# A change to a kernel

A Trainium2 kernel in Tile for eight cores. Each change is traced through the code before it is run; then its result is given, and at the end why.

## The inputs

From the reference program:

~~~python
kernel_name = 'mk_flamingo_gated_d2_seqx_r8_74ca0c'
~~~

The reference program's inputs, by name, type and shape, before any split over the cores:

~~~text
x: bfloat16 [128, 64, 128]
ctx_1024: bfloat16 [128, 64, 128]
g_xattn: bfloat16 [2]
g_ffn: bfloat16 [2]
L0_xattn_Wq: bfloat16 [128, 128]
L0_xattn_bq: bfloat16 [128]
L0_xattn_Wk: bfloat16 [128, 128]
L0_xattn_bk: bfloat16 [128]
L0_xattn_Wv: bfloat16 [128, 128]
L0_xattn_bv: bfloat16 [128]
L0_xattn_Wo: bfloat16 [128, 128]
L0_xattn_bo: bfloat16 [128]
L0_ffn_W1: bfloat16 [8, 128, 512]
L0_ffn_b1: bfloat16 [8, 512]
L0_ffn_W2: bfloat16 [8, 512, 128]
L0_ffn_b2: bfloat16 [8, 128]
L1_xattn_W_vk: bfloat16 [128, 128]
L1_xattn_b_vk: bfloat16 [128]
L1_xattn_W_lk: bfloat16 [128, 128]
L1_xattn_b_lk: bfloat16 [128]
L1_xattn_W_vv: bfloat16 [128, 128]
L1_xattn_b_vv: bfloat16 [128]
L1_xattn_W_lv: bfloat16 [128, 128]
L1_xattn_b_lv: bfloat16 [128]
L1_ffn_gate_w: bfloat16 [8, 128]
L1_ffn_gate_bias: bfloat16 [8]
L1_ffn_w1: bfloat16 [8, 128, 128]
L1_ffn_w3: bfloat16 [8, 128, 128]
L1_ffn_w2: bfloat16 [8, 128, 128]
L1_ffn_sw1: bfloat16 [256, 128]
L1_ffn_sw3: bfloat16 [256, 128]
L1_ffn_sw2: bfloat16 [128, 256]
~~~

## The kernel

This version passes the check below. Parts that the changes do not touch are left out, as marked.

~~~python
import re
import numpy as np
import concourse.tile as tile
from concourse import bass, mybir
from concourse.libnrt import PhysicalAddress, logical_to_physical_core_id
from concourse.kernels.custom_comms.operand import get_peer_info
from concourse.masks import make_identity
BF = mybir.dt.bfloat16
F16 = mybir.dt.float16
F32 = mybir.dt.float32
ACT = mybir.ActivationFunctionType
ALU = mybir.AluOpType
AX = mybir.AxisListType
ET = mybir.EngineType
NG = 4
T = 2
NE = 8
NX = NE + 2
NTH = 42
def input_shard_spec():
    s = (("core_a", "core_b", "hbm"), None, None)
    return {"x": s, "ctx_1024": s}
class Plan:
    def __init__(self, caps):
        self.ops, self.tiles, self.caps, self.acc = [], {}, caps, {}
    def tile(self, name, make, tag=None):
        self.tiles[name] = dict(make=make, tag=tag, users=[])
    def op(self, engs, fn, r=(), w=(), uses=(), lat=0.15, bias=0.0, key=None, table=None):
        if isinstance(engs, tuple):
            engs = [engs]
        o = dict(id=len(self.ops), engs=engs, fn=fn, deps={}, lat=lat, bias=bias, key=key, tiles=[], table=table, name=(list(w) + [""])[0])
        for n in r:
            a = self.acc.setdefault(n, ([], []))
            for p in a[0]:
                o["deps"][p["id"]] = p
        for n in w:
            a = self.acc.setdefault(n, ([], []))
            for p in a[0] + a[1]:
                o["deps"][p["id"]] = p
        for n in r:
            self.acc[n][1].append(o)
        for n in w:
            self.acc[n][0].append(o)
        for n in sorted(set(r) | set(w) | set(uses)):
            if n in self.tiles:
                o["tiles"].append(n)
                self.tiles[n]["users"].append(o)
        self.ops.append(o)
        return o
    def order(self):
        names = {"P": "PE", "A": "ACT", "V": "DVE", "G": "Pool", "S": "SP"}
        out = []
        for item in ORDER.split():
            i, e, where, fill = re.match(r"(\d+)([A-Z])([ca]?)(\d*)$", item).groups()
            o = self.ops[int(i)]
            o["eng"], o["where"], o["fill"] = names[e], where, int(fill or 0)
            assert o["eng"] in [e for e, _ in o["engs"]]
            out.append(o)
        assert len(out) == len(self.ops)
        return out
    def emit(self, order):
        env = {}
        for o in order:
            for n in o["tiles"]:
                if n not in env:
                    env[n] = self.tiles[n]["make"]()
                    if o["where"] == "" and "spare" in self.tiles[n]:
                        self.fill(self.tiles[n]["spare"](env[n]), o["fill"])
            if o["where"] == "c":
                self.fill(env["clk"][:], o["fill"])
            elif o["where"] == "a":
                self.fill(self.room, o["fill"], False)
            o["fn"](env, o["eng"])
    def fill(self, v, count, first=True):
        for _ in range(count):
            self.filler(v, first)
def kernel(tc, ins, outs):
    nc = tc.nc
    out = outs[0][:, :, :]
    ins = {k: v[(slice(None),) * len(v.shape)] for k, v in ins.items()}
    V, G, S_, PE = nc.vector, nc.gpsimd, nc.scalar, nc.tensor
    with (
        nc.allow_low_precision("16-bit operands, fp32 accumulation"),
        tc.sbuf_pool(name="const", bufs=1) as cp,
        tc.sbuf_pool(name="work", bufs=2) as wp,
        tc.psum_pool(name="ps", bufs=2) as pp,
        tc.tile_pool(name="scr", bufs=1, space=bass.MemoryType.DRAM) as dp,
    ):
        caps = {"mm": 2, "att": 2, "z": 3, "acc": 1,
                "P1": 3, "P2": 3, "MB": 2, "xe": 2, "Ym": 2, "GB": 2, "xgt": 2, "h": 6, "qkv": 4,
                "si": 3, "h3s": 2, "hh": 6, "hg": 3}
        plan = Plan(caps)
        cur = [None]
        def op(engs, fn, r=(), w=(), **k):
            o = plan.op(engs, fn, r, w, **k)
            o["group"] = cur[0]
            return o
        def wtile(shape, name, dt=BF):
            return cp.tile(shape, dt, name=name)
        def psum(name, tag, shape, dt=F32):
            n = 1
            for d in shape[1:]:
                n *= d
            n = n if dt == F32 else n // 2
            kept = {}
            def make():
                full = kept["full"] = pp.tile([128, 512], F32, name=tag, tag=tag, bufs=caps[tag])
                v = full[:, 0:n] if dt == F32 else full[:, 0:n].bitcast(dt)
                if len(shape) == 3:
                    v = v.rearrange("p (a b) -> p a b", a=shape[1])
                elif len(shape) == 4:
                    v = v.rearrange("p (a b c) -> p a b c", a=shape[1], b=shape[2])
                return v
            plan.tile(name, make, tag)
            plan.tiles[name]["spare"] = lambda v: kept["full"][:, 384:512]
        def sbuf(name, tag, shape, dt):
            bufs = caps.get(tag, NG)
            plan.tile(name, lambda: wp.tile(shape, dt, name=tag, tag=tag, bufs=bufs), tag if tag in caps else None)
        def mm(o, lhsT, rhs, start=True, stop=True):
            return PE.matmul(o, lhsT=lhsT, rhs=rhs, start=start, stop=stop, skip_group_check=True)
        def evac(o, i, e):
            if e == "ACT":
                S_.activation(o, i, ACT.Copy)
            else:
                V.tensor_copy(o, i)
        def dual(n, extra=0.0):
            return [("ACT", n * 0.833e-3 + 0.052 + extra), ("DVE", n * 1.042e-3 + 0.065)]
        def pe(cols):
            return ("PE", cols * 0.514e-3 + 0.004)
        def products(part, heads):
            return [("DVE", 0.065 + heads * 0.0667)] + ([("Pool", 0.05 + heads * 0.265)] if part else [])
        xr = ins["x"].flatten_outer_dims().rearrange("(n p) c -> p n c", p=128)
        cr = ins["ctx_1024"].flatten_outer_dims().rearrange("(n p) c -> p n c", p=128)
        xall = wtile([128, T * NG, 128], "xall")
        call = wtile([128, T * NG, 128], "call")
        nat = wtile([128, 8, 128], "nat")
        names = ["L0_xattn_Wq", "L0_xattn_Wk", "L0_xattn_Wv", "L0_xattn_Wo",
                 "L1_xattn_W_vk", "L1_xattn_W_lk", "L1_xattn_W_vv", "L1_xattn_W_lv"]
        bcol = wtile([128, 2], "bcol")
        wx = wtile([128, 3, 128], "wx", F16)
        brow = wtile([1, 4, 128], "brow")
        gts = wtile([128, 4], "gts")
        bob = wtile([128, 2, 128], "bob")
        for i in range(2):
            plan.tile(f"W1raw{i}", lambda: wp.tile([128, NE // 2, 512], BF, name="xgt", tag="xgt", bufs=caps["xgt"]), "xgt")
        for n, tag in (("w1", "GB"), ("w3", "GB"), ("w2", "Ym")):
            plan.tile(n, lambda tag=tag: wp.tile([128, NX, 128], BF, name=tag, tag=tag, bufs=caps[tag]), tag)
        W1 = wtile([128, NE, 512], "W1", F16)
        W2 = wtile([128, NE, 4, 128], "W2")
        b2p = wtile([128, T, 128], "b2p")
        gwn = wtile([128, 128], "gwn")
        gbias = wtile([128, NE], "gbias")
        ident = wtile([128, 128], "ident")
        id16 = wtile([128, 128], "id16", F16)
        sel = wtile([128, 16, 128], "sel", F16)
        mhalf = wtile([128, T], "mhalf", F32)
        A = wtile([128, 128], "A")
        ind = wtile([128, 128], "ind")
        neg = wtile([128, 128], "neg")
        thr = wtile([128, T, NTH], "thr", F32)
        Mpad = [wtile([128, 128], f"Mpad{g}", F16) for g in range(NG)]
        Gpad = [wtile([128, 128], f"Gpad{g}", F16) for g in range(NG)]
        land = nc.dram_tensor("land", [8, T * NG, 128, 128], BF)[:, :, :, :]
        tg = wtile([128, 4], "tg", F32)
        natc = wtile([128, 3, 128], "natc", F16)
        wkvT = wtile([128, 2, 128], "wkvT")
        woT = wtile([128, 128], "woT")
        Mf = wtile([128, 128], "Mf")
        wb = wtile([128, 1], "wb", F32)
        wvvT = wtile([128, 2, 128], "wvvT", F16)
        gwT = wtile([128, 128], "gwT")
        wT = {n: wtile([128, NX, 128], n) for n in ("w1T", "w3T", "w2T")}
        def const_ops():
            make_identity(nc, ident[:])
            G.tensor_copy(id16[:], ident[:])
            G.memset(mhalf[:], -0.5)
        BIG = 1.0e30
        HEADS = [(0, SPLIT), (SPLIT, 16)]
        loads = []
        issue = [0.0, 0.0]
        def dload(dst, src, name, kb, wide=True):
            i = issue[0]
            issue[0] = max(i, loads[-8] if len(loads) >= 8 else 0.0) + 0.38
            issue[1] = max(issue[0] + 0.65, issue[1]) + kb / (338.0 if wide else 180.0)
            loads.append(issue[1] + 0.95)
            o = op(("SP", issue[0] - i), lambda env, e: nc.sync.dma_start(out=dst(env) if callable(dst) else dst, in_=src),
                   w=[name], uses=[name[:2]], lat=loads[-1] - issue[0], key=-1000 + i)
            o["kind"] = ""
        op(("Pool", 0.9), lambda env, e: const_ops(), w=["ident", "id16"], key=-10)
        def fn(env, e):
            one = wp.tile([128, 1], F32, name="one")
            V.memset(one[:], 0.0)
            S_.activation(one[:], one[:], ACT.Exp)
        op(("ACT", 1.5), fn, w=["warm"], key=-10)
        clk = wtile([128, 128], "clk", F16)
        op(("DVE", 0.1), lambda env, e: V.memset(clk[:], 0.5), w=["clkw"], key=-900)["kind"] = ""
        psum("clk", "z", [128, 128])
        op(("PE", 3.0), lambda env, e: [mm(env["clk"][:], clk[:], clk[:]) for _ in range(28)], r=["clkw"], w=["clk"], key=-900)["kind"] = ""
        op(("DVE", 0.2), lambda env, e: V.memzero(wx[:]), w=["wx"], key=-10)
        op(("DVE", 0.3), lambda env, e: (V.memzero(b2p[:]), V.memzero(gwn[:])), w=["b2p0", "b2p1", "gwn"], key=-9)
        dload(xall[:, 0:T, :], xr[:, 0:T, :], "x0", 64, False)
        dload(nat[:, 0, :], ins[names[0]], "nat0", 32, False)
        dload(call[:, 0:T, :], cr[:, 0:T, :], "c0", 64, False)
        dload(nat[:, 1, :], ins[names[1]], "nat1", 32, False)
        for i, n in enumerate(["bq", "bk", "bv"]):
            dload(brow[:, i, :], ins["L0_xattn_" + n].unsqueeze(0), f"brow0{i}", 1)
        dload(nat[:, 2, :], ins[names[2]], "nat2", 32, False)
        dload(nat[:, 3, :], ins[names[3]], "nat3", 32, False)
        dload(xall[:, T:, :], xr[:, T:, :], "x1", 192, False)
        dload(call[:, T:, :], cr[:, T:, :], "c1", 192, False)
        dload(gts[:, 0:2], ins["g_xattn"].partition_broadcast(128), "gts0", 10)
        dload(gts[:, 2:4], ins["g_ffn"].partition_broadcast(128), "gts1", 10)
        dload(bob[:, 0, :], ins["L0_xattn_bo"].partition_broadcast(128), "bob0", 32, False)
        for i in range(2):
            dload(lambda env, i=i: env[f"W1raw{i}"][:], ins["L0_ffn_W1"][4 * i:4 * i + 4].rearrange("e c f -> c e f"), f"W1raw{i}", 512)
        for t in range(T):
            dload(b2p[t:2 * NE:2, t, :], ins["L0_ffn_b2"], f"b2p{t}", 2)
        for i in range(4, 8):
            dload(nat[:, i, :], ins[names[i]], f"nat{i}", 32, False)
        dload(bcol[:, 0:1], ins["L1_xattn_b_lk"].unsqueeze(1), "bcol0", 10)
        dload(bcol[:, 1:2], ins["L1_xattn_b_vk"].unsqueeze(1), "bcol1", 10)
        dload(brow[:, 3, :], ins["L1_xattn_b_vv"].unsqueeze(0), "brow3", 1)
        dload(bob[:, 1, :], ins["L1_xattn_b_lv"].partition_broadcast(128), "bob1", 32, False)
        dload(gwn[0:8, :], ins["L1_ffn_gate_w"], "gwn", 2)
        dload(gbias[:], ins["L1_ffn_gate_bias"].partition_broadcast(128), "gbias", 10)
        dload(W2[:], ins["L0_ffn_W2"].rearrange("e (k p) o -> p e k o", p=128), "W2", 1024, False)
        for n in ("w1", "w3"):
            dload(lambda env, n=n: env[n][:, 0:NE, :], ins["L1_ffn_" + n].rearrange("e i d -> i e d"), n, 256, False)
            dload(lambda env, n=n: env[n][:, NE:, :], ins["L1_ffn_s" + n].rearrange("(s i) d -> i s d", i=128), n + "s", 64, False)
        dload(lambda env: env["w2"][:, 0:NE, :], ins["L1_ffn_w2"].rearrange("e d i -> d e i"), "w2", 256, False)
        dload(lambda env: env["w2"][:, NE:, :], ins["L1_ffn_sw2"].rearrange("d (s i) -> d s i", i=128), "w2s", 64, False)
        def center(i, j, key):
            def fn(env, e):
                c0 = wp.tile([128, 1], F32, name="c0")
                V.tensor_copy(c0[:], nat[:, i, 0:1])
                V.tensor_scalar(natc[:, j, :], nat[:, i, :], c0[:], None, op0=ALU.subtract)
            op(("DVE", 0.4), fn, r=[f"nat{i}"], w=[f"natc{j}"], key=key)
        center(0, 0, -5)
        for nm_, lst in (("ptq", [0, 1]), ("ptv", [2, 3])):
            psum(nm_, "mm", [128, 4, 128], BF)
            def fn(env, e, nm_=nm_, lst=lst):
                for i in lst:
                    if i == 0:
                        PE.transpose(env[nm_][:, i % 2, :].bitcast(F16), natc[:, 0, :], id16[:])
                    else:
                        PE.transpose(env[nm_][:, i % 2, :], nat[:, i, :], ident[:])
            op(("PE", 0.22), fn, r=["natc0", "ident", "id16"] + [f"nat{i}" for i in lst], w=[nm_], key=-4)
        def fn(env, e):
            evac(wx[:, 0, :], env["ptq"][:, 0, :].bitcast(F16), e)
            evac(wkvT[:, 0, :], env["ptq"][:, 1, :], e)
        op([("DVE", 0.4), ("ACT", 0.33)], fn, r=["ptq"], w=["wx", "wkvT"], key=-4)
        def fn(env, e):
            V.tensor_copy(wx[0:1, 0:2, :], brow[:, 0:2, :])
            V.tensor_copy(wx[0:1, 2, :].rearrange("p (d e) -> p e d", d=8), brow[:, 2, :].rearrange("p (e d) -> p e d", d=8))
        op(("DVE", 0.3), fn, r=["brow00", "brow01", "brow02"], w=["wx"], key=-4)
        def fn(env, e):
            evac(wkvT[:, 1, :].rearrange("p (d e) -> p e d", d=8), env["ptv"][:, 0, :].rearrange("p (e d) -> p e d", d=8), e)
            evac(woT[:], env["ptv"][:, 1, :], e)
        op([("DVE", 0.4), ("ACT", 0.33)], fn, r=["ptv"], w=["wkvT", "woT"], key=-4)
        def fn(env, e):
            S_.activation(tg[:], gts[:], ACT.Tanh)
        op(("ACT", 0.1), fn, r=["gts0", "gts1"], w=["tg"], key=-1)
        def fn(env, e):
            V.tensor_scalar(tg[:, 2:3], tg[:, 2:3], 0.5, None, op0=ALU.mult)
            V.tensor_scalar(bob[:, 0, :], bob[:, 0, :], tg[:, 0:1], None, op0=ALU.mult)
        op(("DVE", 0.25), fn, r=["bob0"], w=["tg", "bob0"], key=-1)
        def fn(env, e):
            V.tensor_copy(A[:], ident[:])
            V.memset(A[0:1, :], -1.0)
            V.memset(A[0:1, 0:1], 0.0)
        op(("DVE", 0.35), fn, r=["ident"], w=["A"], key=0)
# ... lines 272 to 277 left out
        def fn(env, e):
            for j in range(NTH):
                k = j - 17
                v = float(k) if k >= 1 else float(np.nextafter(np.float32(k - 1), np.float32(1e9)))
                G.memset(thr[:, :, j:j + 1], v)
# ... lines 283 to 285 left out
        def fn(env, e):
            V.memzero(ind[:])
            V.memset(ind[0:1, 0:64], 1.0)
            V.memset(ind[32:33, 64:128], 1.0)
            V.memzero(neg[:])
            V.memset(neg[0:1, 64:128], -BIG)
            V.memset(neg[32:33, 0:64], -BIG)
# ... lines 293 to 299 left out
        def fn(env, e):
            pf = env["pf"]
            mm(pf[:, 0:128], nat[:, 5, :], natc[:, 1, :])
            mm(pf[:, 128:129], natc[:, 1, :], bcol[:, 0:1])
            mm(pf[:, 129:130], nat[:, 5, :], bcol[:, 1:2])
        op(("PE", 0.2), fn, r=["nat5", "natc1", "bcol0", "bcol1"], w=["pf"], key=16)
        def fn(env, e):
            pf = env["pf"]
            V.tensor_scalar(Mf[:], pf[:, 0:128], sc, None, op0=ALU.mult)
            V.tensor_scalar(Mf[:, 0:1], pf[:, 129:130], sc, None, op0=ALU.mult)
            V.tensor_scalar(wb[:], pf[:, 128:129], sc, None, op0=ALU.mult)
# ... lines 311 to 314 left out
        def fn(env, e):
            PE.transpose(env["ptx"][:, 0, :].bitcast(F16), natc[:, 2, :], id16[:])
            PE.transpose(env["ptx"][:, 1, :], nat[:, 7, :], ident[:])
        op(("PE", 0.15), fn, r=["natc2", "nat7", "ident", "id16"], w=["ptx"], key=17)
        def fn(env, e):
            V.tensor_copy(wvvT[:, 0, :], env["ptx"][:, 0, :].bitcast(F16))
            V.tensor_copy(wvvT[0:1, 0, :], brow[:, 3, :])
            V.tensor_copy(wvvT[:, 1, :], env["ptx"][:, 1, :])
# ... lines 323 to 329 left out
                def fn(env, e, a=a, b=b, pn=pn, sn=sn, cnt=cnt):
                    for j in range(a, b):
                        PE.transpose(env[pn][:, j - a, :], env[sn][:, j, :] if cnt > 1 else gwn[:], ident[:])
# ... lines 333 to 342 left out
            def stats(env, e):
                for t in range(T):
                    V.bn_stats(env[n + "st"][:, t, :], xin(env, t))
            op(("DVE", 0.41), stats, r=[xname], w=[n + "st"], lat=0.1)
            def aggr(env, e):
                for t in range(T):
                    V.bn_aggr(env[n + "mv"][:, t, :], env[n + "st"][:, t, :])
# ... lines 350 to 361 left out
                def norm(env, e, t=t):
                    rs, o, i = env[n + "rs"], env[n + "xn"][:, t, c:], xin(env, t)[:, c:]
                    if e == "ACT":
                        S_.activation(o, i, ACT.Identity, bias=rs[:, 1, t:t + 1], scale=rs[:, 0, t:t + 1])
                    else:
                        V.tensor_scalar(o, i, env[n + "mv"][:, t, 0:1], rs[:, 0, t:t + 1], op0=ALU.subtract, op1=ALU.mult)
                op([("ACT", 0.39), ("DVE", 0.25)], norm, r=[n + "rs", n + "rb", n + "mv", xname, n + "xn"], w=[f"{n}xn{t}"], bias=0.3)
        def flip(n, srcs, src, dst, tag, dt=F16, uses=()):
            psum(n + dst + "p", "mm", [128, T, 128], dt)
            sbuf(n + dst, tag, [128, T, 128], dt)
            def fn(env, e):
                for t in range(T):
                    PE.transpose(env[n + dst + "p"][:, t, :], src(env, t), (ident if dt == BF else id16)[:])
            op(pe(256), fn, r=srcs + ["ident", "id16"], w=[n + dst + "p"], uses=uses)
            op(dual(256), lambda env, e: evac(env[n + dst][:], env[n + dst + "p"][:], e), r=[n + dst + "p"], w=[n + dst])
        def attn0(g):
# ... lines 378 to 387 left out
            for t in range(T):
# ... lines 389 to 391 left out
                def fn(env, e, t=t, m=m):
                    pq = env[m + "pq"]
                    mm(pq[:], env[n + "xnT"][:, t, :], wx[:].rearrange("p a b -> p (a b)"), True, False)
                    mm(pq[:, 128:384], env[f"g{g}_ctxT"][:, t, :], wkvT[:].rearrange("p a b -> p (a b)"), False, True)
                op(pe(640), fn, r=[n + "xnT", f"g{g}_ctxT", "wx", "wkvT"], w=[m + "pq"], uses=["clk"] if g == 0 else [])
                op(dual(384), lambda env, e, m=m: evac(env[m + "qkv"][:], env[m + "pq"][:], e), r=[m + "pq"], w=[m + "qkv"])
                sbuf(m + "P1", "P1", [128, 256, 8], F16)
                for part, (a, b) in enumerate(HEADS):
                    def fn(env, e, m=m, a=a, b=b):
                        qkv = env[m + "qkv"]
                        q = qkv[:, 8 * a:8 * b].rearrange("p (h d) -> p h d", d=8).unsqueeze(2).to_broadcast([128, b - a, 16, 8])
                        k = qkv[:, 128:256].rearrange("p (e d) -> p e d", d=8).unsqueeze(1).to_broadcast([128, b - a, 16, 8])
                        (V if e == "DVE" else G).tensor_tensor(
                            env[m + "P1"][:, 16 * a:16 * b, :].rearrange("p (h e) d -> p h e d", e=16), q, k, op=ALU.mult)
# ... lines 406 to 411 left out
                        def fn(env, e, m=m, a=a, b=b):
                            P1 = env[m + "P1"][:, 16 * a:16 * b]
                            (V if e == "DVE" else G).tensor_tensor(P1[:, :, 0:4], P1[:, :, 0:4], P1[:, :, 4:8], op=ALU.add)
                        op([("DVE", 0.335), ("Pool", 1.1)], fn, r=[m + "P10"] + ([m + "P11"] if part else []),
                           w=[f"{m}P4{part}"], uses=[m + "P1"])
                def fn(env, e, m=m, n_=n_):
                    for d in range(n_):
                        mm(env[m + "S"][:], id16[:], env[m + "P1"][:, :, d], d == 0, d == n_ - 1)
# ... lines 420 to 424 left out
                op(pe(256), lambda env, e, m=m: mm(env[m + "S"][:].rearrange("p (h e) -> p h e", e=16), ident[:],
                                                  env[m + "nmx"][:].unsqueeze(2).to_broadcast([128, 16, 16]), False, True),
                   r=[m + "nmx"], w=[m + "S"])
                sbuf(m + "P2", "P2", [128, 16, 9, 16], F16)
# ... lines 429 to 432 left out
                    def fn(env, e, m=m, a=a, b=b):
                        P2 = env[m + "P2"][:, a:b]
                        w_ = P2[:, :, 8, :].unsqueeze(2).to_broadcast([128, b - a, 8, 16])
                        v = env[m + "qkv"][:, 256:384].rearrange("p (d e) -> p d e", e=16).unsqueeze(1).to_broadcast([128, b - a, 8, 16])
                        (V if e == "DVE" else G).tensor_tensor(P2[:, :, 0:8, :], w_, v, op=ALU.mult)
# ... lines 438 to 442 left out
                        def fn(env, e, m=m, a=a, b=b):
                            P2 = env[m + "P2"][:, a:b]
                            (V if e == "DVE" else G).tensor_tensor(P2[:, :, :, 0:8], P2[:, :, :, 0:8], P2[:, :, :, 8:16], op=ALU.add)
                        op([("DVE", 0.365), ("Pool", 1.25)], fn, r=[m + "P20"] + ([m + "P21"] if part else []),
                           w=[f"{m}P3{part}"], uses=[m + "P2"])
                def fn(env, e, m=m, pre=pre):
                    n_ = 8 if pre else 16
                    for k in range(n_):
                        mm(env[m + "AV"][:], id16[:], env[m + "P2"][:, :, :, k], k == 0, k == n_ - 1)
# ... lines 452 to 461 left out
            def fn(env, e):
                for t in range(T):
                    mm(env[n + "po"][:, t, :], env[n + "cxT"][:, t, :], woT[:], t == 0, t == T - 1)
# ... lines 465 to 469 left out
        def bcast_rows(n, pad, padname, tag, g, fast):
# ... lines 471 to 476 left out
            plan.tile(n + "scr", lambda: dp.tile([16, 128], F16, name=f"{tag}scr{g}"))
# ... lines 478 to 484 left out
        def bcast_pair(n, name, ks, tag):
            psum(name, tag, [128, len(ks), T, 128])
            def fn(env, e):
                for i, k in enumerate(ks):
                    for t in range(T):
                        mm(env[name][:, i, t, :], sel[:, 2 * k + t, :], env[n + "T"][:], i == 0 and t == 0, i == len(ks) - 1 and t == T - 1)
            op(pe(512), fn, r=[n + "T", "sel"], w=[name])
        def ffn0(g):
# ... lines 493 to 498 left out
            def fn(env, e):
                s = env[n + "s"]
                V.tensor_tensor(s[:], env[x1][:, :, 0], env[x1][:, :, 1], op=ALU.add)
                V.scalar_tensor_tensor(s[:], env[n + "mv"][:, :, 0], -2.0, s[:], op0=ALU.mult, op1=ALU.add)
            op(("DVE", 0.27), fn, r=[x1, n + "mv"], w=[n + "s"])
            def fn(env, e):
                s = env[n + "s"]
                V.tensor_tensor(s[:], s[:], env[n + "rs"][:, 0, :], op=ALU.mult)
            op(("DVE", 0.08), fn, r=[n + "rs"], w=[n + "s"])
            def fn(env, e):
                s, ge = env[n + "s"], env[n + "ge"]
                V.tensor_tensor(ge[:], s[:].unsqueeze(2).to_broadcast([128, T, NTH]), thr[:], op=ALU.is_ge)
            op(("DVE", 0.16), fn, r=[n + "s", "thr"], w=[n + "ge"])
            def fn(env, e):
                ge = env[n + "ge"]
                V.tensor_tensor(ge[:, :, 0:NTH - 2], ge[:, :, 0:NTH - 2], ge[:, :, 2:NTH], op=ALU.subtract)
            op(("DVE", 0.16), fn, w=[n + "ge"])
            def fn(env, e):
                V.tensor_reduce(Mpad[g][:, 0:16].rearrange("p (e t) -> p t e", t=T),
                                env[n + "ge"][:, :, 0:NTH - 2].rearrange("p t (j e) -> p t e j", e=NE), axis=AX.X, op=ALU.add)
# ... lines 519 to 524 left out
            for par in range(2):
# ... lines 526 to 541 left out
                    def fn(env, e, par=par, c2=c2, q=q):
                        for c in range(2):
                            f = (c2 * 2 + c) * 128
                            for k in range(par, NE, 2):
                                mm(env[f"{q}z{c2}"][:, c], W1[:, k, f:f + 128], env[n + "xe"][:, k], k < 2, k >= 6)
                    op(pe(2048), fn, r=[q + "xe0", q + "xe4"] + [f"W1_{k}" for k in range(NE)], w=[f"{q}z{c2}"], uses=[n + "xe", q + "h0", q + "h1"])
                    def fn(env, e, c2=c2, q=q):
                        h, z = env[f"{q}h{c2}"], env[f"{q}z{c2}"]
                        if e == "ACT":
                            S_.activation(h[:], z[:], ACT.Relu)
                        else:
                            V.tensor_scalar(h[:], z[:], 0.0, None, op0=ALU.max)
                    op(dual(512), fn, r=[f"{q}z{c2}"], w=[f"{q}h{c2}"], bias=0.2)
                for t in range(T):
                    psum(f"{q}Y{t}", "z", [128, 4, 128])
                    def fn(env, e, par=par, t=t, q=q):
                        for k in range(4):
                            mm(env[f"{q}Y{t}"][:], env[f"{q}h{k // 2}"][:, k % 2, t, :], W2[:, par::2, k, :], k == 0, k == 3)
                    op(pe(2048), fn, r=[q + "h0", q + "h1", "W2"], w=[f"{q}Y{t}"])
                    def fn(env, e, par=par, t=t, q=q):
                        Y, Ym = env[f"{q}Y{t}"], env[n + "Ym"]
                        if e == "DVE":
                            msk = Mpad[g][:, par * T + t:2 * NE:2 * T]
                            V.tensor_tensor(Ym[:, t, par], Y[:], msk.unsqueeze(2).to_broadcast([128, 4, 128]), op=ALU.mult)
                        else:
                            for k in range(4):
                                e2 = (2 * k + par) * T + t
                                S_.activation(Ym[:, t, par, k, :], Y[:, k, :], ACT.Copy, scale=env[n + "M32"][:, e2:e2 + 1])
                    op([("DVE", 0.6), ("ACT", 1.0)], fn, r=[f"{q}Y{t}", f"Mpad{g}", n + "M32"], w=[f"{q}Ym{t}"], uses=[n + "Ym"])
            psum(n + "acc", "mm", [128, T, 128])
            lv = LEVELS[g]
            names_ = [f"{n}{p}Ym{t}" for p in range(2) for t in range(T)]
# ... lines 574 to 586 left out
            def fn(env, e):
                acc = env[n + "acc"]
                for t in range(T):
                    mm(acc[:, t, :], env[n + "T"][:], b2p[:, t, :], t == 0, False)
                for par, k in terms:
                    mm(acc[:], id16[:], env[n + "Ym"][:, :, par, k, :], False, (par, k) == terms[-1])
            op(pe(256 * (1 + len(terms))), fn, r=names_ + [n + "T", "b2p0", "b2p1", "id16"], w=[n + "acc"], uses=[n + "Ym"])
            sbuf(f"x2_{g}", "x2", [128, T, 128], F32)
            op(("DVE", 0.4), lambda env, e: V.scalar_tensor_tensor(env[f"x2_{g}"][:], env[n + "acc"][:], tg[:, 2:3], env[x1][:],
                                                                op0=ALU.mult, op1=ALU.add),
               r=[n + "acc", x1, "tg"], w=[f"x2_{g}"])
        def xattn1(g):
            n = f"c{g}_"
# ... lines 600 to 603 left out
            def fn(env, e):
                if e == "ACT":
                    S_.activation(env[n + "kf"][:], env[n + "pk"][:], ACT.Identity, bias=wb[:])
                else:
                    V.tensor_scalar(env[n + "kf"][:], env[n + "pk"][:], wb[:], None, op0=ALU.add)
# ... lines 609 to 616 left out
            def fn(env, e):
                S = env[n + "S"]
                for t in range(T):
                    mm(S[:, t, :], ind[:], neg[:], t == 0, False)
                    mm(S[:, t, :], env[n + "xnT"][:, t, :], env[n + "kf"][:, t, :], False, True)
            op(pe(512), fn, r=[n + "xnT", n + "kf", "ind", "neg"], w=[n + "S"])
            sbuf(n + "nm", "nm", [128, 4, T], F32)
# ... lines 624 to 626 left out
            def fn(env, e):
                nm = env[n + "nm"]
                for t in range(T):
                    S_.activation(env[n + "ex"][:, t, :], env[n + "S"][:, t, :], ACT.Exp, bias=nm[:, 0, t:t + 1],
                                  accum_out=nm[:, 1, t:t + 1])
# ... lines 632 to 637 left out
            def fn(env, e):
                for t in range(T):
                    mm(env[n + "pv"][:, t, :], env[n + "xnT"][:, t, :], wvvT[:, 0, :], t == 0, t == T - 1)
            op(pe(256), fn, r=[n + "xnT", "wvvT", n + "nm"], w=[n + "pv"])
            for t in range(T):
                def fn(env, e, t=t):
                    ri = env[n + "nm"][:, 2, t:t + 1]
                    if e == "ACT":
                        S_.activation(env[n + "vv"][:, t, :], env[n + "pv"][:, t, :], ACT.Copy, scale=ri)
                    else:
                        V.tensor_scalar(env[n + "vv"][:, t, :], env[n + "pv"][:, t, :], ri, None, op0=ALU.mult)
# ... lines 649 to 651 left out
            def fn(env, e):
                pn = env[n + "pn"]
                for t in range(T):
                    mm(pn[:, t, :], env[ctxT][:, t, :], wvvT[:, 1, :], t == 0, False)
                    mm(pn[:, t, :], env[n + "ex"][:, t, :], env[n + "vv"][:, t, :], False, t == T - 1)
            op(pe(512), fn, r=[ctxT, n + "ex", n + "vv0", n + "vv1", "wvvT"], w=[n + "pn"], uses=[n + "vv"])
            op(dual(256), lambda env, e: evac(env[n + "vp"][:], env[n + "pn"][:], e), r=[n + "pn"], w=[n + "vp"])
            flip(n, [n + "ex"], lambda env, t: env[n + "ex"][:, t, :], "exT", "exT")
            psum(n + "po", "att", [128, T, 128])
            def fn(env, e):
                for t in range(T):
                    mm(env[n + "po"][:, t, :], env[n + "exT"][:, t, :], env[n + "vp"][:, t, :], t == 0, t == T - 1)
            op(pe(256), fn, r=[n + "exT", n + "vp"], w=[n + "po"])
            sbuf(f"x3_{g}", "x3", [128, T, 128], F32)
            def fn(env, e):
                for t in range(T):
                    V.scalar_tensor_tensor(env[f"x3_{g}"][:, t, :], env[n + "po"][:, t, :], env[n + "nm"][:, 3, t:t + 1],
                                           env[n + "xb"][:, t, :], op0=ALU.mult, op1=ALU.add)
            op(("DVE", 0.53), fn, r=[n + "po", n + "xb", n + "rg"], w=[f"x3_{g}"], uses=[n + "nm"])
        def router(g):
            n = f"d{g}_"
            x3 = f"x3_{g}"
            layernorm(n, lambda env, t: env[x3][:, t, :], x3, None, "d", feat0=False)
            flip(n, [n + "xn0", n + "xn1"], lambda env, t: env[n + "xn"][:, t, :], "xnT", "xnTd", uses=[n + "xn"])
            psum(n + "pl", "mm", [128, T, NE])
            sbuf(n + "mx", "gmx", [128, 3, T], F32)
            sbuf(n + "ex", "gex", [128, T, NE], F32)
            sbuf(n + "sb", "gsb", [128, T, 2 * NE], F32)
            def fn(env, e):
                for t in range(T):
                    mm(env[n + "pl"][:, t, :], env[n + "xnT"][:, t, :], gwT[:, 0:NE], t == 0, t == T - 1)
            op(("PE", 0.06), fn, r=[n + "xnT", "gwT0"], w=[n + "pl"])
            op(("DVE", 0.1), lambda env, e: V.tensor_reduce(env[n + "mx"][:, 0, :], env[n + "pl"][:], axis=AX.X, op=ALU.max),
               r=[n + "pl"], w=[n + "mx"])
            op(("DVE", 0.09), lambda env, e: V.tensor_tensor(
                env[n + "ex"][:], env[n + "pl"][:], env[n + "mx"][:, 0, :].unsqueeze(2).to_broadcast([128, T, NE]), op=ALU.subtract),
               r=[n + "pl", n + "mx"], w=[n + "u"], uses=[n + "ex"])
            op(("ACT", 0.1), lambda env, e: S_.activation(env[n + "ex"][:], env[n + "ex"][:], ACT.Tanh, scale=0.5),
               r=[n + "u"], w=[n + "th"], uses=[n + "ex"])
            def fn(env, e):
                ex, sb, mx = env[n + "ex"], env[n + "sb"], env[n + "mx"]
                V.tensor_scalar(sb[:, :, 0:NE], ex[:], -1.0, 1.0, op0=ALU.mult, op1=ALU.add)
                V.reciprocal(sb[:, :, 0:NE], sb[:, :, 0:NE])
                V.scalar_tensor_tensor(ex[:], ex[:], 1.0, sb[:, :, 0:NE], op0=ALU.add, op1=ALU.mult)
                V.tensor_reduce(mx[:, 1, :], ex[:], axis=AX.X, op=ALU.add)
            op(("DVE", 0.78), fn, r=[n + "th", n + "mx"], w=[n + "ex"], uses=[n + "sb"])
            def fn(env, e):
                mx, ex, sb = env[n + "mx"], env[n + "ex"], env[n + "sb"]
                for t in range(T):
                    V.scalar_tensor_tensor(sb[:, t, 0:NE], gbias[:], mx[:, 1, t:t + 1], ex[:, t, :], op0=ALU.mult, op1=ALU.add)
                V.reciprocal(mx[:, 2, :], mx[:, 1, :])
            op(("DVE", 0.36), fn, r=[n + "ex", "gbias"], w=[n + "mx", n + "sb"])
            def fn(env, e):
                sb = env[n + "sb"]
                for t in range(T):
                    V.max(sb[:, t, NE:], sb[:, t, 0:NE])
            op(("DVE", 0.16), fn, w=[n + "sb"])
            def fn(env, e):
                ex, sb = env[n + "ex"], env[n + "sb"]
                for t in range(T):
                    V.scalar_tensor_tensor(sb[:, t, 0:NE], sb[:, t, 0:NE], sb[:, t, NE + 1:NE + 2], ex[:, t, :],
                                           op0=ALU.is_ge, op1=ALU.mult)
            op(("DVE", 0.16), fn, r=[n + "ex"], w=[n + "sb"])
            op(("DVE", 0.09), lambda env, e: V.tensor_tensor(
                Gpad[g][:, 0:16].rearrange("p (e t) -> p t e", t=T), env[n + "sb"][:, :, 0:NE],
                env[n + "mx"][:, 2, :].unsqueeze(2).to_broadcast([128, T, NE]), op=ALU.mult),
               r=[n + "sb", n + "mx"], w=[f"Gpad{g}"])
            bcast_rows(n, Gpad[g], f"Gpad{g}", "GB", g, g in FASTG)
        def accumulators():
            full = pp.tile([128, 2, T, 128], F32, name="acc", tag="acc", bufs=caps["acc"])
            plan.room = full[:, 1, 0, :]
            return full[:, 0]
        def ffn1(g):
            n, x3 = f"d{g}_", f"x3_{g}"
            plan.tiles[n + "acc"] = dict(make=lambda: accumulators(), tag="acc", users=[], spare=lambda v: plan.room)
            order = list(range(NE, NX, 2)) + list(range(0, NE, 2))
            for e_ in order:
                q = f"{n}{e_}"
                wn = [f"{w}{4 * (e_ // 4)}" for w in ("w1T", "w3T")]
                psum(q + "h1", "z", [128, 2, T, 128])
                psum(q + "h3", H3TAG, [128, 2, T, 128])
                def fn(env, e, e_=e_, q=q):
                    for c in range(2):
                        mm(env[q + "h1"][:, c], wT["w1T"][:, e_ + c, :], env[n + "xnT"][:])
                    for c in range(2):
                        mm(env[q + "h3"][:, c], wT["w3T"][:, e_ + c, :],
                           env[n + "xnT"][:])
                op(pe(1024), fn, r=[n + "xnT"] + wn, w=[q + "h1", q + "h3"])
                sbuf(q + "si", "si", [128, 2, T, 128], BF)
                sbuf(q + "hh", "hh", [128, 2, T, 128], BF)
                op(("ACT", 0.48), lambda env, e, q=q: S_.activation(env[q + "si"][:], env[q + "h1"][:], ACT.Silu),
                   r=[q + "h1"], w=[q + "si"], table="silu")
                if (g, e_) in HHACT:
                    sbuf(q + "h3s", "h3s", [128, 2, T, 128], BF)
                    op(("ACT", 0.48), lambda env, e, q=q: S_.activation(env[q + "h3s"][:], env[q + "h3"][:], ACT.Copy),
                       r=[q + "h3"], w=[q + "h3s"])
                    op([("DVE", 0.335), ("Pool", 1.1)], lambda env, e, q=q: (V if e == "DVE" else G).tensor_tensor(
                        env[q + "hh"][:], env[q + "si"][:], env[q + "h3s"][:], op=ALU.mult), r=[q + "si", q + "h3s"], w=[q + "hh"])
                else:
                    op(("DVE", 0.6), lambda env, e, q=q: V.tensor_tensor(env[q + "hh"][:], env[q + "si"][:], env[q + "h3"][:], op=ALU.mult),
                       r=[q + "si", q + "h3"], w=[q + "hh"])
                last = q + "hh"
                if e_ < NE:
                    last = q + "hg"
                    sbuf(last, "hg", [128, 2, T, 128], BF)
                    if g in FASTG:
                        bcast_pair(n, q + "gb", [e_, e_ + 1], GBTAG)
                        op(("DVE", 0.6), lambda env, e, q=q: V.tensor_tensor(env[q + "hg"][:], env[q + "hh"][:], env[q + "gb"][:], op=ALU.mult),
                           r=[q + "hh", q + "gb"], w=[last])
                    else:
                        op([("DVE", 0.335), ("Pool", 1.1)], lambda env, e, q=q, e_=e_: (V if e == "DVE" else G).tensor_tensor(
                            env[q + "hg"][:], env[q + "hh"][:], env[n + "B"][:, e_:e_ + 2], op=ALU.mult), r=[q + "hh", n + "B"], w=[last])
                def fn(env, e, e_=e_, last=last):
                    for c in range(2):
                        for t in range(T):
                            mm(env[n + "acc"][:, t, :], env[last][:, c, t, :], wT["w2T"][:, e_ + c, :],
                               e_ == order[0] and c == 0 and t == 0, e_ == order[-1] and c == 1 and t == T - 1)
                op(pe(512), fn, r=[last, f"w2T{4 * (e_ // 4)}"], w=[n + "acc"])
            plan.tile(f"fo{g}", lambda: cp.tile([128, T, 128], BF, name=f"fo{g}"))
            op(("DVE", 0.4), lambda env, e: V.scalar_tensor_tensor(env[f"fo{g}"][:], env[n + "acc"][:], tg[:, 3:4], env[x3][:],
                                                                op0=ALU.mult, op1=ALU.add),
               r=[n + "acc", x3, "tg"], w=[f"fo{g}"])
            op(("SP", 0.4), lambda env, e: nc.sync.dma_start(out=orr[:, 0, T * g:T * g + T, :], in_=env[f"fo{g}"][:]),
               r=[f"fo{g}"], w=[f"own{g}"])
            op(("Pool", 1.5), lambda env, e: send(g, env[f"fo{g}"]), r=[f"fo{g}"], w=["remote"], lat=2.5)
            op(("Pool", 3.0), lambda env, e: receive(g), w=["remote"])
        rows = out.flatten_outer_dims().rearrange("(r n p) c -> r n p c", r=8, p=128)
        orr = out.flatten_outer_dims().rearrange("(r n p) c -> p r n c", r=8, p=128)
        def send(g, fo):
            for arm in tc.SwitchCoreId([ET.Pool]):
                r = arm.logical % 8
                root = arm.logical - r
                if r == 0:
                    if g == 0:
                        cc.wait_entry_barrier(synchronizes=[land])
                else:
                    dst = PhysicalAddress.from_phys(logical_to_physical_core_id(root, arm.node_id_4, trn_type="TRN2"))
                    info = get_peer_info(arm.pa, dst)
                    cc.remote_dma(land[r, T * g:T * g + T].rearrange("n p c -> p n c"), fo[:], remote_sem=cc.sems[g],
                                  pid=info.peer_pid, routing_id=info.peer_routing_id, dma_engine_mask=info.peer_dma_mask)
        def receive(g):
            last = g == NG - 1
            for arm in tc.SwitchCoreId([ET.Pool, ET.SP] if last else [ET.Pool]):
                r = arm.logical % 8
                root = arm.logical - r
                if r == 0:
                    total = 0
                    for k in range(1, 8):
                        src = PhysicalAddress.from_phys(logical_to_physical_core_id(root + k, arm.node_id_4, trn_type="TRN2"))
                        total += bin(get_peer_info(src, arm.pa).peer_dma_mask).count("1")
                    cc.wait_inc(cc.sems[g], total, acquire=[land[:, T * g:T * g + T]])
                    (nc.sync if last else G).dma_start(out=rows[1:8, T * g:T * g + T], in_=land[1:8, T * g:T * g + T])
        for g in range(NG):
            cur[0] = g
            for stage in (attn0, ffn0, xattn1, router, ffn1):
                stage(g)
        cur[0] = None
        plan.filler = lambda v, first=True: mm(v, clk[:], clk[:], first, True)
        order = plan.order()
        with tc.collective(replica_groups=[list(range(8))], shared_outs=[land], sems=NG) as cc:
            with tc.manual_schedule(engines={ET.PE, ET.Activation, ET.DVE, ET.Pool, ET.SP}):
                plan.emit(order)
SPLIT = 12
FASTM = ()
PRE = (2, 3)
SPRE = ()
LEVELS = (2, 2, 2, 2)
HHACT = [(0, 0), (0, 4), (0, 8), (1, 0), (1, 4), (1, 8), (2, 0), (2, 4), (2, 8), (3, 0), (3, 4), (3, 8)]
FASTG = (2, 3)
MBTAG = "z"
GBTAG = "att"
H3TAG = "att"
SELKEY = 4
ORDER = """
    0G 1A 2V 6S 5V 3P 7S 70V 8S 4V 67G 49V 9S 10S 11S 12S 99V 13S 41V 314G 14S 104G 100V 107P 271G 42P 15S 101V
    611G 108V 102G 44A 16S 17S 45V 360G 18S 69G 103V 106A 19S 105A 43Pc23 193G 20S 658G 46A 531G 21S 109Pc1 71G
    110A 22S 112Pc6 23S 433V 125P 24S 266V 113A 126A 434V 115V 614P 47A 114V 441P 615A 25S 442A 274P 26S 275A 128V
    27S 116P 267V 28S 435V 127V 29S 52P 48V 56P 53A 147G 268V 129P 606V 618G 57A 117V 269G 607V 30S 72V 118P 58P
    31S 130V 119A 68G 62P 32S 59A 608V 270V 60P 120V 33S 131P 272A 111G 54P 34S 61A 74P 273V 35S 436G 75V 132A
    276P 36S 64P 63A 121V 134G 697P 37S 133V 277A 122P 38S 65A 39S 55A 437V 704G 76V 40S 73V 278G 698A 279P 123V
    50P 438G 280A 124V 77P 609G 135P 439A 78V 440A 282G 281V 51A 79P 292P 80A 136V 66G 610V 443P 293A 137V 283P
    444A 445G 295V 613A 294V 612A 485G 446P 138P 447A 284V 296P 139A 448V 449G 140P 524P 297V 285P 525A 141V 298P
    286A 353P 142V 299A 83P 354A 450P 288V 301G 84A 300V 85P 461P 143V 86A 451V 302P 144G 462A 150V 145G 287V 464G
    452P 89P 146V 151V 453A 303V 616P 149A 152V 289P 463V 617A 455G 90A 153V 148A 454V 97P 619P 98A 620A 160P 154V
    456G 457V 161A 156P 290V 157A 634P 304V 291V 158S 95P 621V 635A 465P 155G 96A 622G 636V 305P 186P 458P 306A
    637G 466V 187A 307P 159S 467P 459V 91P 308V 468A 92A 460V 470G 638P 469V 309V 81P 472G 623P 639V 82A 310V 471V
    311V 317V 640P 93P 312G 624V 641A 87P 162V 94A 625P 171G 473P 88A 318V 643V 163P 626A 319V 474V 320V 475V 321V
    628V 476P 323P 164A 165P 627V 322G 324A 477A 325S 313V 642V 172P 315A 166A 629V 645G 316A 478P 167P 173V 644V
    326S 479V 327P 174P 168V 480V 646P 328V 175A 481V 169P 630V 482G 647V 483G 488V 648V 176P 170A 484V 489V 329V
    338G 178P 487A 490V 491V 486A 492V 177A 332P 493G 179A 180G 494P 631P 498P 333A 341P 632V 181V 182G 499A 633V
    495A 183G 496S 649P 339P 342A 650A 651P 184P 340A 652V 330P 185V 497S 653V 196G 188V 345P 331A 654V 189V 655V
    661V 656G 190V 334P 346A 191G 657V 662V 659V 336P 663V 660A 192V 664V 195A 665V 194V 335A 666G 671P 500V 509G
    197P 343P 672V 198A 337V 199P 344A 501P 200V 348G 201A 347V 667P 512P 668A 202V 502A 349G 669S 203V 209P 204P
    513A 350G 510P 210V 205V 206V 207P 511A 351P 208A 503P 670S 352V 355V 363G 211P 514P 504A 356V 212V 357G 358G
    213V 507P 515A 214V 359V 215G 362V 216G 505P 361A 673V 508A 682G 217V 364P 676P 506V 219V 218V 516P 365V 677A
    518G 366P 517A 683P 367V 520G 368A 519G 371P 220P 685P 221A 369V 684A 370V 372V 373A 521V 222P 246P 686A 223V
    224V 376P 225A 522P 247A 377V 235P 226V 689P 523V 227V 534G 237A 374P 526V 687P 690A 228V 375V 229V 527V 230V
    378P 248V 236A 528G 231P 674P 529G 232A 379V 233S 238G 688V 251P 675A 530V 380V 240P 253A 533V 680P 252A 381V
    382V 242A 383G 254V 234S 241A 678P 681V 532A 243G 384V 692V 386A 535P 257P 385V 536A 679V 694G 387P 537P 258A
    239P 691G 538V 388A 259V 539A 542Pa1 389P 390V 244V 255G 418Pa2 391V 693V 245P 260V 695P 249G 696V 392A 420A
    402Pa1 540V 393V 544A 547P 707G 407P 419A 543V 250P 541V 394V 545P 256P 699V 261P 395V 700V 408A 396V 701G
    262V 548A 702G 397V 546V 409A 263S 398P 421V 264G 399A 703V 549P 403A 410V 400S 706V 705A 550V 404A 708P8 413P
    551V 709A 405G 552V 710P 414A 553V 711V 401S 554G 415V 406P5 712A 715P 424P 555V 556V 265G 557V 558Pa1 559V
    425A 713V 560Pa5 589P 714V 561V 716V 562V 720P 411V 416V 590A 412Pa5 426V 422G 563A 417P 717A 721A 564V 718P
    591A 571P 719A 427V 592G 423P 573A 565V 722P 428P 723V 572A 576P 429V 583P 578A 574V 430S 431G 724V 577A 575P
    566V 596P 725V 584A 567V 579V 597A 568V 585V 726G 569Pa3 727G 570A 598V 580Pa3 728V 581V 586P 730A 729A 587V
    593Pa2 582P 594V 432G 731P 599P 732A 588P 600V 769P 733P 595P 770A 734V 744P 735V 736A 771V 601P 745A 602V
    746A 762P 737V 603S 604G 749P 764A 747V 763A 756P 738V 750A 765V 748P 757A 739V 740V 751A 741V 758V 742Pa8
    743A 752V 753Pa2 759P 754V 605G 760V 766Pa5 755P 767V 772P 761P 773V 768P 774P 775V 776S 777G 778G
"""
~~~

## The check

Each version is built for the chip and then run in the instruction-level simulator with its race detector on. The run must end, and the outputs must be finite and agree with the reference within bounds. A version can fail by a data race, a semaphore race, a deadlock, NaN or inf, wrong values, a read of memory that it has not written, or a refusal by the build. The simulator fills memory that was never written with NaN and refuses most reads of bytes that still belong to an earlier tile. Tile gives a tile its slot at its first write; tiles of one tag take their slots in the order in which the code first writes them, while other ready work may be reordered; a deadlock over slots is found when the kernel is built.

## Change 1, to the kernel above

~~~diff
--- before.py
+++ after.py
@@ -51,7 +51,7 @@
         names = {"P": "PE", "A": "ACT", "V": "DVE", "G": "Pool", "S": "SP"}
         out = []
         for item in ORDER.split():
-            i, e, where, fill = re.match(r"(\d+)([A-Z])([ca]?)(\d*)$", item).groups()
+            i, e, where, fill = re.match(r"(\d+)([A-Z])([cab]?)(\d*)$", item).groups()
             o = self.ops[int(i)]
             o["eng"], o["where"], o["fill"] = names[e], where, int(fill or 0)
             assert o["eng"] in [e for e, _ in o["engs"]]
@@ -68,6 +68,10 @@
                         self.fill(self.tiles[n]["spare"](env[n]), o["fill"])
             if o["where"] == "c":
                 self.fill(env["clk"][:], o["fill"])
+            elif o["where"] == "b":
+                new = next(n for n in self.tiles if n.endswith("acc") and n[0] == "d" and n not in env)
+                env[new] = self.tiles[new]["make"]()
+                self.fill(self.room, o["fill"], False)
             elif o["where"] == "a":
                 self.fill(self.room, o["fill"], False)
             o["fn"](env, o["eng"])
@@ -850,12 +854,12 @@
     382V 242A 383G 254V 234S 241A 678P 681V 532A 243G 384V 692V 386A 535P 257P 385V 536A 679V 694G 387P 537P 258A
     239P 691G 538V 388A 259V 539A 542Pa1 389P 390V 244V 255G 418Pa2 391V 693V 245P 260V 695P 249G 696V 392A 420A
     402Pa1 540V 393V 544A 547P 707G 407P 419A 543V 250P 541V 394V 545P 256P 699V 261P 395V 700V 408A 396V 701G
-    262V 548A 702G 397V 546V 409A 263S 398P 421V 264G 399A 703V 549P 403A 410V 400S 706V 705A 550V 404A 708P8 413P
-    551V 709A 405G 552V 710P 414A 553V 711V 401S 554G 415V 406P5 712A 715P 424P 555V 556V 265G 557V 558Pa1 559V
-    425A 713V 560Pa5 589P 714V 561V 716V 562V 720P 411V 416V 590A 412Pa5 426V 422G 563A 417P 717A 721A 564V 718P
-    591A 571P 719A 427V 592G 423P 573A 565V 722P 428P 723V 572A 576P 429V 583P 578A 574V 430S 431G 724V 577A 575P
-    566V 596P 725V 584A 567V 579V 597A 568V 585V 726G 569Pa3 727G 570A 598V 580Pa3 728V 581V 586P 730A 729A 587V
-    593Pa2 582P 594V 432G 731P 599P 732A 588P 600V 769P 733P 595P 770A 734V 744P 735V 736A 771V 601P 745A 602V
-    746A 762P 737V 603S 604G 749P 764A 747V 763A 756P 738V 750A 765V 748P 757A 739V 740V 751A 741V 758V 742Pa8
-    743A 752V 753Pa2 759P 754V 605G 760V 766Pa5 755P 767V 772P 761P 773V 768P 774P 775V 776S 777G 778G
+    262V 548A 702G 397V 546V 409A 263S 398P 421V 264G 399A 703V 549Pb2 403A 410V 400S 706V 705A 550V 404A 708P8
+    413P 551V 709A 405G 552V 710P 414A 553V 711V 401S 554G 415V 406P5 712A 715P 424P 555V 556V 265G 557V 558Pa1
+    559V 425A 713V 560Pa5 589P 714V 561V 716V 562V 720P 411V 416V 590A 412Pa5 426V 422G 563A 417P 717A 721A 564V
+    718P 591A 571P 719A 427V 592G 423P 573A 565V 722P 428P 723V 572A 576P 429V 583P 578A 574V 430S 431G 724V 577A
+    575P 566V 596P 725V 584A 567V 579V 597A 568V 585V 726G 569Pa3 727G 570A 598V 580Pa3 728V 581V 586P 730A 729A
+    587V 593Pa2 582P 594V 432G 731P 599P 732A 588P 600V 769P 733P 595P 770A 734V 744P 735V 736A 771V 601P 745A
+    602V 746A 762P 737V 603S 604G 749P 764A 747V 763A 756P 738V 750A 765V 748P 757A 739V 740V 751A 741V 758V
+    742Pa8 743A 752V 753Pa2 759P 754V 605G 760V 766Pa5 755P 767V 772P 761P 773V 768P 774P 775V 776S 777G 778G
 """
~~~

### Trace

1. Hunks.
 - `order`: the pattern's class gains `b`, so `549Pb2` parses as id 549, engine P, where "b", fill 2.
 - `emit`: a new `b` branch takes the first `d…acc` name not in `env`, calls its `make`, and sends fillers to `self.room` with `first=False`. It touches tag "acc" (`caps["acc"]` = 1, one PSUM bank) and `plan.room`.
 - `ORDER`: `549P` becomes `549Pb2`. The other changed lines are the same items rewrapped.

2. Which group and stage is 549? The SP stores `own` sit at 263, 430, 603 and 776, each followed by its send and receive. Group 2 therefore runs from 433 to 605.
 - Its ffn1 has 5+7+6+7+6 = 31 operations before the closing `scalar_tensor_tensor` at 602, so it starts at 571. Op 549 is an earlier PE op of group 2 that does not use an accumulator.
 - Group 1's ffn1 has 5+6+5+6+5 = 27 operations, 402 to 428, with 429 the closing op. Its accumulator matmuls are 406, 412, 417, 423 and 428.
 - Group 0's ffn1 runs from 235 to 261. Its accumulator matmuls start at 239 and end at 261, and 262 is the read by VectorE.

3. Which name does `next(...)` return? `self.tiles` holds d0_acc, d1_acc, d2_acc and d3_acc in that order. Router names begin with "d", xattn1 with "c". The prefix of ffn0 is left out, so nothing is rested on it. At 549, 239P has already been emitted, so d0_acc is in `env`; 406P comes later in the list ("415V 406P5"), so d1_acc is not. The result is d1_acc, whose entry has a `make` that calls `accumulators()`. The name is bound and legal, and no StopIteration arises.

4. Slot and deadlock. With one buffer, d1_acc's first write waits for the release of d0_acc, whose accessors end with 262V. In the list, 261P and 262V both precede 549. PE therefore waits at 549 for a VectorE op whose own producers are emitted earlier, and nothing before 262V waits on a PE op at or after 549. The next owner, d2_acc, is still first written at 575P, and d1's last read 429V is emitted before it ("576P 429V … 575P"). Slot order d0, d1, d2, d3 is unchanged. No cycle follows.

5. Does a fill reach d0's room after d1 takes the bank? The `a` fills with d0's room are 542Pa1, 418Pa2 and 402Pa1, all listed before 549. The first `a` after 549 is 558Pa1, which follows 406. `plan.room` was rebound at 549 to d1's view, so no stale handle is used.

6. What does the filler write? `self.fill(self.room, 2, False)` runs `mm(v, clk[:], clk[:], False, True)` twice. The operands are `clk`, fp16 [128,128], written by the memset, into fp32 PSUM. They are legal. The room is `full[:, 1, 0, :]`, columns 256 to 383 of the 512-column bank, bytes 1024 to 1535. With `start=False` the matmul adds where the written-bit is set and overwrites where it is clear.

7. Which state are those bits in at 549? Trip by trip on the acc bank:
 - 239P, the first accumulator matmul of group 0 with `start=True` (e_=8, c=0, t=0), clears the whole 2 KiB bank over all four quadrants. The Trainium skill's PSUM page gives that zero region. Columns 256 to 383 are now clear.
 - 542Pa1 makes one filler with `start=False`. It finds clear bits, so it overwrites with 128·0.25 = 32 and sets the bits of columns 256 to 383.
 - 418Pa2 and 402Pa1 add three more, on bytes of the same tile d0_acc, bringing the value to 128.
 - The later group-0 accumulator matmuls all have `start=False`, so they clear nothing. 262V only reads, and VectorE does not change the bits, by the same page.
 - At 549 the bits of columns 256 to 383 are therefore set, and the data there is d0_acc's.

8. Is there a start between the new tile and the fill? `make` only allocates; it issues no matmul. The branch fills straight after it. The first `start=True` in d1_acc is in 406P, many items later. So the first filler at 549 adds to bytes of d1_acc that no instruction has written under d1_acc, and reads the value left by d0_acc.

9. Did the earlier version ever do this? The `a` fills can be compared by state.
 - Before: 406P5 has where "" and d1_acc not in `env`, so its fillers use `spare` with `first=True`, clearing the bank before writing the room.
 - 575P creates d2_acc with no filler and starts the bank itself; the next room fill, 569Pa3, is after it and meets clear bits.
 - 748P likewise precedes 742Pa8, 753Pa2 and 766Pa5.
 Each room's first filler thus either has a start or follows a start on its own tile. The new branch is the only place where it does neither.

10. Could the sum spoil an output? The room is not read by any printed op; 429V reads `full[:, 0]` only. 406P's start, with its fill of 5 now skipped because d1_acc is in `env`, clears the bank again; later `a` fills overwrite the room, then add. The filler's values are finite, so outputs stay right and neither E nor F follows.

11. Orders between engines: the two fillers and 549 are all on TensorE, in issue order, and PSUM writes land in that order. VectorE's read at 262V is waited on through the slot release. No bank conflict opens.

12. Weighing. Slots, names and order close. What remains is certain on every schedule: at 549 an accumulating matmul reads 512 bytes per partition still holding d0_acc's data, since the bits were set by 542, 418 and 402 and nothing clears them before. The simulator follows those bits and refuses most reads of bytes that still belong to an earlier tile. The values would be harmless, so the residual doubt is only whether this accumulate counts as such a read. The forecast is a refused stale read at the first filler before 549.

Verdict before the run: it reads memory that it has not written, or goes out of bounds (chance of passing: 16 in 100).

### Result

The version read memory that it had not written, or went out of bounds.

~~~text
concourse.bass_interp.WorkerFailure: Worker process crashed during simulation: 1 (exit code 1), 2 (exit code 1), 3 (exit code 1), 4 (exit code 1), 5 (exit code 1), 6 (exit code 1), 7 (exit code 1), 8 (exit code 1)
Worker 1 raised RuntimeError: Attempt to read data for psum tensor acc_2342 (id: 153) accessed memory that's potentially conflicting with
- acc_1689 (line 725, id: 139)
~~~

## Trying a fix

Steps 7, 8 and 12 found this fault: `acc_2342` is d1_acc, read by the accumulating filler before 549, and `acc_1689` is d0_acc, whose bytes remain there. The repair must make fillers in the new accumulator overwrite; the `b` branch alone lacks a start.

~~~diff
--- before.py
+++ after.py
@@ -72,5 +72,5 @@
                 new = next(n for n in self.tiles if n.endswith("acc") and n[0] == "d" and n not in env)
                 env[new] = self.tiles[new]["make"]()
-                self.fill(self.room, o["fill"], False)
+                self.fill(self.room, o["fill"])
             elif o["where"] == "a":
                 self.fill(self.room, o["fill"], False)
~~~

With `first=True` both fillers before 549 clear the bank's written-bits and overwrite the room, as the fillers of 406P5 did. No sum of d1_acc is open yet, and 406 starts the bank again before 558Pa1. The slot wait moves to 549, after 262V in the list, so no cycle is expected. A second fault hidden behind the first is the small remaining risk. Chance of passing: 93 in 100.

The patched version passed the check.

The run confirms that overwriting fillers remove the refused read and that the early slot wait closes no cycle; the patched version was not run on a chip. The patch cures the fault, since nothing is added to old bytes, and gives up no part of the change. "the `b` branch alone lacks a start" is too wide: the `a` branch also passes `False`, but its fillers follow a start on their own tile. No other place needs mending.

## Why change 1 failed

The Trainium skill's PSUM page states that a matmul without `first_mm` adds where the written-bit is set; a new tile in the same bank does not clear the bits. Before the change, the fillers of 406P5 went through `spare` with `first=True`, so the first write to the second accumulator's room overwrote it.

On a chip (not run) only the checker objects: no printed op reads the room, and 406P starts the real columns afresh.

The trace in hindsight. The forecast was right. Step 8 decided it, and step 7 supplied the other half; its values 32 and 128 recount (128·0.25, four fillers). Steps 2 to 5 also recount: 31 and 27 operations, d1_acc as the name picked, and 558Pa1 as the next `a` fill after 549. Step 9's "the only place where it does neither" holds for all four rooms.

The result settles step 12's doubt whether an accumulating matmul counts as a read. The simulation was reached, so step 4's absence of a build deadlock stands. Step 10's claim that outputs stay right was not tested by the failing run, which stopped at the read; the patched version passed with overwriting fillers.

To carry over. When filler matmuls are moved ahead of an accumulator tile's first start, check whether they carry a start themselves: in a reused PSUM bank, written-bits left by the previous tile turn a matmul without one into a read of that tile's data.
